# A change to a kernel

A Trainium2 kernel in raw Bass. Each change is traced through the code before it is run; then its result is given, and at the end why.

## The inputs

The reference program's inputs, by name, type and shape:

~~~text
x: float32 [4, 512, 512]
ctx_1024: float32 [4, 512, 256]
L0_xattn_Wq: float32 [512, 512]
L0_xattn_bq: float32 [512]
L0_xattn_Wk: float32 [256, 512]
L0_xattn_bk: float32 [512]
L0_xattn_Wv: float32 [256, 512]
L0_xattn_bv: float32 [512]
L0_xattn_Wkv_dca: float32 [256, 1024]
L0_xattn_bkv_dca: float32 [1024]
L0_xattn_qn_w: float32 [32]
L0_xattn_qn_b: float32 [32]
L0_xattn_kn_w: float32 [32]
L0_xattn_kn_b: float32 [32]
L0_xattn_kn_dca_w: float32 [32]
L0_xattn_kn_dca_b: float32 [32]
L0_xattn_Wo: float32 [512, 512]
L0_xattn_bo: float32 [512]
L0_ffn_Wr: float32 [512, 7]
L0_ffn_br: float32 [7]
L0_ffn_gate_bias: float32 [7]
L0_ffn_Wup: float32 [7, 512, 512]
L0_ffn_bup: float32 [7, 512]
L0_ffn_Wgate: float32 [7, 512, 512]
L0_ffn_bgate: float32 [7, 512]
L0_ffn_Wdown: float32 [7, 512, 512]
L0_ffn_bdown: float32 [7, 512]
L0_ffn_Wsu: float32 [512, 512]
L0_ffn_bsu: float32 [512]
L0_ffn_Wsg: float32 [512, 512]
L0_ffn_bsg: float32 [512]
L0_ffn_Wsd: float32 [512, 512]
L0_ffn_bsd: float32 [512]
~~~

## The kernel

This version passes the check below. Parts that the changes do not touch are left out, as marked.

~~~python
from contextlib import ExitStack
import numpy as np
import concourse.bass as bass
from concourse import mybir
F32 = mybir.dt.float32
F16 = mybir.dt.float16
BF16 = mybir.dt.bfloat16
I32 = mybir.dt.int32
U32 = mybir.dt.uint32
ALU = mybir.AluOpType
ACT = mybir.ActivationFunctionType
AX = mybir.AxisListType
ds = bass.ds
P = 128
B = 4
S = 512
D = 512
C = 256
H = 16
HD = D // H
NDCA = 16
NMAIN = S - NDCA
TB = S // P
NT = B * TB
KD = D // P
KC = C // P
CH = D // P
E = 7
NM = 3
TOP = 2
NBLK = (B * S * TOP + E * (P - 1)) // P
NSLOT = NBLK * P
NFIRST = 8
NBASE = 4
WS = 16.0
QS = 32.0
LN_EPS = 1e-5
HEAD_EPS = 1e-6
VSEG = 5
PAIR = 2
UNROLL = 4
E_EARLY = 2
# ... lines 43 to 48 stand in the diff
        return
    eng.wait_ge(sem, value)
class Map:
    def __init__(self, nc, base, limit):
        self.nc, self.at, self.limit = nc, base, limit
    def __call__(self, name, shape, dt):
        size = int(np.prod(shape[1:])) * (2 if dt in (F16, BF16) else 4)
        t = self.nc.alloc_sbuf_tensor_at(name, shape, dt, offset=self.at)
        self.at += -(-size // 32) * 32
        assert self.at <= self.limit, (name, self.at, self.limit)
        return t
def build(nc, t, out, upto=99, dbg=None):
    ctx = ExitStack()
    mine = []
    def sem(name):
        mine.append(nc.alloc_semaphore(name=name))
        return mine[-1]
    def end_stage():
        nc.clear_and_free_semaphores(mine)
        nc.all_engine_barrier()
        mine.clear()
    def dram(name, shape, dt):
        return nc.dram_tensor(name, shape, dt, kind="Internal").ap()
    with ctx:
        q_dram = dram("q_dram", (3, B * D, S), F16)
        k_dram = dram("k_dram", (3, B * D, S), F16)
        x1_dram = dram("x1_dram", (B * S, D), F32)
        xT_dram = dram("xT_dram", (P, B // 2 * KD * 2 * S), F16)
        xs_dram = dram("xs_dram", (NSLOT, D), F32)
        ys_dram = dram("ys_dram", (NSLOT, D), F32)
        W_BYTES = E * NM * 2 * KD * D * 2
        PER_E = W_BYTES // E
        w_exp = nc.alloc_sbuf_tensor_at("w_exp", [P, 2 * E, NM, 2, KD // 2, D], F16, offset=SBUF_LO)
        late_sb = Map(nc, SBUF_LO + 2 * PER_E, SBUF_LO + 3 * PER_E)
        xT_late = late_sb("xT_late", [P, B // 2, KD, 2, S], F16)
        of_first = late_sb("of_first", [P, NBASE, D], F32)
        LATE_AT = late_sb.at
        V_BYTES = B * H * VSEG * HD * 4
        O_BYTES = B * KD * 2 * S * 2
        CONST = 2848 + 256 + 2 * HD * 4 + 2 * 32
        const = Map(nc, SBUF_HI - CONST, SBUF_HI)
        ident = const("ident", [P, P], F32)
        ident_b = const("ident_b", [P, P], BF16)
        ones = const("ones", [P, 2, HD], F32)
        m_main = const("m_main", [P, 1], F32)
        m_dca = const("m_dca", [P, 1], F32)
        slot = const("slot", [P, TOP, NT], I32)
        prob = const("prob", [P, TOP, NT], F32)
        pmat = const("pmat", [P, NT, 3, E + 1], F32)
        blk_k = const("blk_k", [P, NBLK], I32)
        blk_w = const("blk_w", [P, NBLK], I32)
        ws_tile = const("ws_tile", [P, 1], F32)
        seen = const("seen", [P, 1], F32)
        b_up = const("b_up", [P, KD], F32)
        b_gate = const("b_gate", [P, KD], F32)
        AUX_AT = SBUF_HI - CONST - 4096
        bias = nc.alloc_sbuf_tensor_at("bias", [P, 2, D], F32, offset=AUX_AT)
        WO_AT = SBUF_HI - CONST - 2 * KD * D * 2
        wo = nc.alloc_sbuf_tensor_at("wo", [P, 2, KD, D], F16, offset=WO_AT)
        V_AT = (WO_AT - V_BYTES) // 32 * 32
        v_all = nc.alloc_sbuf_tensor_at("v_all", [P, VSEG, B * H, HD], F32, offset=V_AT)
        O_AT = V_AT - O_BYTES
        oT_all = nc.alloc_sbuf_tensor_at("oT_all", [P, B, KD, 2, S], F16, offset=O_AT)
        zero = nc.alloc_sbuf_tensor_at("zero", [P, D], F32, offset=O_AT + (B - 1) * KD * 2 * S * 2)
        half_sb = Map(nc, SBUF_LO, V_AT)
        q_st = half_sb("q_st", [P, 2, 2, CH, PAIR * P], F16)
        k_st = half_sb("k_st", [P, 2, 2, CH, PAIR * P], F16)
        HALVES_AT = half_sb.at
        STK_AT = SBUF_LO + E_EARLY * PER_E
        stk_sb = Map(nc, STK_AT, STK_AT + 2 * SLOTS * S * 2)
        q_stk = stk_sb("q_stk", [P, SLOTS, S], F16)
        k_stk = stk_sb("k_stk", [P, SLOTS, S], F16)
        A_RAW_AT = stk_sb.at
        a_raw = nc.alloc_sbuf_tensor_at("a_raw", [P, 2, D], F32, offset=A_RAW_AT)
        late_heads = Map(nc, O_AT + (B - 1) * KD * 2 * S * 2 + 2 * S * 2, O_AT + O_BYTES)
        q_hi = late_heads("q_hi", [P, 2, S], F16)
        k_hi = late_heads("k_hi", [P, 2, S], F16)
        nm = nc.alloc_sbuf_tensor_at("nm", [P, TB, HEAD_GROUP, HD], BF16, offset=O_AT - P * TB * 2)
        w_names = ("L0_ffn_Wup", "L0_ffn_Wgate", "L0_ffn_Wdown")
        s_dram = [t[n].rearrange("(k p) n -> p k n", p=P) for n in ("L0_ffn_Wsu", "L0_ffn_Wsg", "L0_ffn_Wsd")]
# ... lines 129 to 179 left out
def project(nc, t, sem, g_):
# ... lines 181 to 233 left out
    with ExitStack() as ps:
# ... lines 235 to 253 left out
        def store(sp, b, j):
# ... lines 255 to 257 left out
            slot = j // PAIR
            for buf, dst, hi, lo, done in ((q_st, q_dram, "q_h", "q_l", st_q), (k_st, k_dram, "k_h", "k_l", st_k)):
                sp.wait_ge(s[hi], g + 1)
                sp.wait_ge(s[lo], g + 1)
                for r, part in enumerate((0, 0, 1) if dst is q_dram else (0, 1, 0)):
                    d = dst[r, ds(b * D, D), slot * PAIR * P:(slot + 1) * PAIR * P]
                    sp.dma_start(d.rearrange("(c p) t -> p c t", p=P), buf[:, slot, part]).then_inc(done[slot], 16)
# ... lines 265 to 732 left out
def attend(nc, t, sem, g_):
# ... lines 734 to 751 left out
    names = """m_mm mrow t_mm exp sum_1 sums_mm d_mm v_mm dca_mm d_seen d_rec rec_main rec_dca o_main o_dca o_sum o_hi o_lo"""
# ... lines 753 to 757 left out
    with ExitStack() as ps:
# ... lines 759 to 765 left out
        def probs(n, k):
# ... lines 767 to 800 left out
        def _(pool):
# ... lines 802 to 804 left out
            def p_sums(w):
                at_least(pool, s["sums_mm"], (w - SUMS) // G + 1)
                pool.wait_ge(s["exp"], TB * w + 2)
                pool.tensor_tensor(p_sum[:, w % SUMS, :], probs(w, 0), probs(w, 1), ALU.add).then_inc(s["sum_1"], 1)
# ... lines 809 to 834 left out
        def _(act):
# ... lines 836 to 840 left out
            def exps(w, k):
# ... lines 842 to 848 left out
                act.activation(probs(w, k), psT[:, k % 2], ACT.Exp, scale=SCALE / (QS * QS)).then_inc(s["exp"], 1)
# ... lines 850 to 928 left out
        def _(pe):
# ... lines 930 to 943 left out
            def scores_t(w, k):
# ... lines 945 to 947 left out
                at_least(pe, s["exp"], TB * w + k - 1)
# ... lines 949 to 959 left out
            def third_sums(gr):
                pe.wait_ge(s["exp"], TB * (gr * G + G - 1) + 3)
                four(psX, lambda n: ones[:, 0, :], gr, lambda n: probs(n, 2), False, False)
            def last_sums(gr):
                pe.wait_ge(s["exp"], TB * (gr * G + G))
                four(psX, lambda n: ones[:, 1, :], gr, lambda n: probs(n, TB - 1), False, True).then_inc(s["d_mm"], 1)
            def values(gr, k):
                if k == 0:
                    at_least(pe, s["o_main"], gr)
                pe.wait_ge(s["exp"], TB * (gr * G + G - 1) + k + 1)
                four(psO, lambda n: v_all[:, k, n, :], gr, lambda n: probs(n, k), k == 0, k == TB - 1).then_inc(s["v_mm"], 1)
            def dca(gr):
                pe.wait_ge(s["d_seen"], gr + 1)
                four(psX, lambda n: v_all[:, TB, n, :], gr, lambda n: probs(n, TB - 1), True, True).then_inc(s["dca_mm"], 1)
# ... lines 974 to 983 left out
                    values(gr, 2)
                if h == 5:
                    dca(gr)
                if h == 6:
                    values(gr, 3)
            for p in range(PERIODS):
                for h in range(2 * TB):
                    if h == 1 and scored(p) and p:
                        scores(p, 1)
                    if h == 2 * TB - 1 and scored(p):
                        max_rows(p)
                    if h == 2 * TB - 1 and scored(p + 1):
                        scores(p + 1, 0)
                    if scored(p - 2):
                        chunk(p - 2, h)
                    if scored(p - 1):
                        scores_t(G * (p - 1) + h // 2, 2 * (h % 2))
                        scores_t(G * (p - 1) + h // 2, 2 * (h % 2) + 1)
                    if h == 2 and scored(p):
                        scores(p, 2)
                    if h == 2 and scored(p - 2):
                        third_sums(p - 2)
                    if h == 4 and scored(p):
                        scores(p, 3)
def output(nc, t, sem, g_):
    w_exp, ident, oT_all, wo, slot, prob, pmat, blk_k, blk_w, b_up, b_gate = (
        g_[k] for k in "w_exp ident oT_all wo slot prob pmat blk_k blk_w b_up b_gate".split())
    low = Map(nc, SBUF_LO + E_EARLY * g_["PER_E"], g_["O_AT"])
    xn2 = low("xn2", [P, NT, D], F32)
    XT_AT = low.at
    xT_all = low("xT_all", [P, B, KD, 2, S], F16)
    nT = low("nT", [P, KD, P], F32)
    logits = low("logits", [P, NT, E], F32)
    R = [P, NT, E]
    br = low("br", [P, E], F32)
    gb = low("gb", [P, E], F32)
    tri = low("tri", [P, P], F32)
    ones = low("ones_r", [P, P], F32)
    ramp_i = low("ramp_i", [P, E], I32)
    ramp = low("ramp", [P, E], F32)
    bidx_i = low("bidx_i", [P, NBLK], I32)
    bidx = low("bidx", [P, NBLK], F32)
    lg, bg, eq, cand, prod, member, within, tile_n, scan_a, scan_b, place = (
        low("r_" + n, R, F32) for n in "lg bg eq cand prod member within tile_n scan_a scan_b place".split())
    oh = [low(f"oh{k}", R, F32) for k in range(TOP)]
    top = low("top", [P, NT], F32)
    sel = low("sel_l", [P, TOP, NT], F32)
    mx = low("r_mx", [P, NT], F32)
    ex = low("r_ex", [P, TOP, NT], F32)
    den = low("r_den", [P, NT], F32)
    ph16 = low("ph16", [P, NT, E + 1], F16)
    cnt_i = low("cnt_i", [P, E], I32)
    nblk = low("nblk", [P, E], F32)
    cum_a = low("cum_a", [P, E], F32)
    cum_b = low("cum_b", [P, E], F32)
    base = low("base", [P, E], F32)
    slot_f = low("slot_f", [P, TOP, NT], F32)
    cmpb = low("cmpb", [P, NBLK, E - 1], F32)
    blk_f = low("blk_f", [P, NBLK], F32)
    wrap = low("wrap", [P, NBLK], F32)
    mid = Map(nc, g_["O_AT"], g_["V_AT"])
    XT = KD * 2 * S * 2
    again = [Map(nc, XT_AT + b * XT, XT_AT + (b + 1) * XT) for b in range(3)]
    u = [mid("f_u0", [P, KD, S], F32), again[0]("f_u1", [P, KD, S], F32)]
    uT = [mid("f_uT0", [P, KD, 2, S], F16), again[2]("f_uT1", [P, KD, 2, S], F16)]
    g = mid("f_g", [P, KD, S], F32)
    gT = [mid("f_gT0", [P, KD, 2, S], F16), again[1]("f_gT1", [P, KD, 2, S], F16)]
    sb = Map(nc, g_["V_AT"], g_["WO_AT"])
    wr = sb("wr", [P, KD, E], F32)
    bo = sb("bo", [P, D], F32)
    x_in = sb("o_x", [P, 3, D], F32)
    x1 = sb("o_x1", [P, 3, D], F32)
    x1_again = sb("o_x1_again", [P, 3, D], F32)
    y = sb("o_y", [P, 2, D], F32)
    st = sb("o_st", [P, 2, 6], F32)
    st_seen = sb("o_st_seen", [P, 1], F32)
    mv = sb("o_mv", [P, 2, 2], F32)
    ve = sb("o_ve", [P, 2, 1], F32)
    sd = sb("o_sd", [P, 2, 1], F32)
    rs = sb("o_rs", [P, 2, 1], F32)
# ... lines 1064 to 1070 stand in the diff
    xT_st = [sem("o_xT_stored0"), sem("o_xT_stored1")]
# ... lines 1072 to 1077 stand in the diff
    def over_experts(x):
        return x.unsqueeze(2).broadcast_to(R)
    with ExitStack() as ps:
        def bank(name):
            return ps.enter_context(nc.psum_tensor(name, [P, 512], F32))
        psY = [bank("o_psY0"), bank("o_psY1")]
        psN = [bank("o_psN0"), bank("o_psN1")]
        psE = [bank("o_psE0"), bank("o_psE1")]
        psR, psW = bank("o_psR"), bank("o_psW")
        ring = psE + psY + psN
        block = ps.enter_context(nc.Block())
        def nth_chunk(kind, grp, c):
            return KD * ORDER.index((kind, grp)) + c
        def chunk_bank(kind, grp, c):
            return ring[nth_chunk(kind, grp, c) % len(ring)]
        @block.sync
        def _(sp):
            x_rows = t["x"].rearrange("b s d -> (b s) d")
            def load(n):
                at_least(sp, s["x1_r"], n - 2)
                sp.dma_start(x_in[:, n % 3], x_rows[n * P:(n + 1) * P, :]).then_inc(x_ld[n % 3], 16)
            load(1)
            load(2)
            sp.dma_start(wr[:, :, :], t["L0_ffn_Wr"].rearrange("(k p) n -> p k n", p=P)).then_inc(s["r_loaded"], 16)
            sp.dma_start(br[:, :], t["L0_ffn_br"].partition_broadcast(P)).then_inc(s["br_loaded"], 16)
            sp.dma_start(gb[:, :], t["L0_ffn_gate_bias"].partition_broadcast(P)).then_inc(s["br_loaded"], 16)
            sp.dma_start(b_up[:, :], t["L0_ffn_bsu"].rearrange("(c p) -> p c", p=P), allow_slow_non_contiguous=True).then_inc(s["col_loaded"], 16)
            sp.dma_start(b_gate[:, :], t["L0_ffn_bsg"].rearrange("(c p) -> p c", p=P), allow_slow_non_contiguous=True).then_inc(s["col_loaded"], 16)
            for n in range(NT + 1):
                if n < NT:
                    sp.wait_ge(s["x1_r"], n + 1)
                    sp.dma_start(g_["x1_dram"][n * P:(n + 1) * P, :], x1[:, n % 3]).then_inc(x1_st[n % 3], 16)
                if n + 3 < NT:
                    load(n + 3)
            def again(m):
                sp.wait_ge(x1_st[m % 3], 16 * (m // 3 + 1))
                at_least(sp, s["d_r"], m - 2)
                sp.dma_start(x1_again[:, m % 3], g_["x1_dram"][m * P:(m + 1) * P, :]).then_inc(again_ld[m % 3], 16)
            for m in range(3):
                again(m)
            for b in range(B // 2, B):
                sp.wait_ge(s["xT_l"], TB * (b + 1))
                sp.dma_start(g_["xT_dram"][:, (b - B // 2) * KD * 2 * S:(b - B // 2 + 1) * KD * 2 * S],
                             xT_all[:, b, :, :, :].rearrange("p k x s -> p (k x s)")).then_inc(xT_st[b - B // 2], 16)
            for m in range(NFIRST):
                sp.wait_ge(s["d_r"], m + 1)
                sp.dma_start(g_["x1_dram"][m * P:(m + 1) * P, :], y[:, m % 2]).then_inc(y_st[m % 2], 16)
                if m + 3 < NFIRST:
                    again(m + 3)
            for k in range(3):
                sp.wait_ge(x1_st[k], 16 * ((NT - 1 - k) // 3 + 1))
            for q in xT_st:
                sp.wait_ge(q, 16)
            for q in y_st:
                sp.wait_ge(q, 8 * NFIRST)
        @block.gpsimd
        def _(pool):
            pool.wait_ge(g_["x0_loaded"], 16)
            pool.wait_ge(g_["bo_loaded"], 16)
            pool.tensor_tensor(x_in[:, 0], g_["a_raw"][:, 0, :], g_["a_raw"][:, 1, :], ALU.add).then_inc(s["xb_r"], 1)
            pool.memset(tri[:, :], 1.0).then_inc(s["const0"], 1)
            pool.memset(ones[:, :], 1.0).then_inc(s["const1"], 1)
            pool.iota(ramp_i[:, :], pattern=[[-1, E]], base=E, channel_multiplier=0).then_inc(s["iota"], 1)
            pool.iota(bidx_i[:, :], pattern=[[1, NBLK]], base=0, channel_multiplier=0).then_inc(s["iota"], 1)
            pool.wait_ge(s["const0"], 1)
            pool.affine_select(out=tri[:, :], in_=tri[:, :], compare_op=ALU.is_ge, fill=0.0, base=-1,
                               pattern=[[1, P]], channel_multiplier=-1).then_inc(s["const1"], 1)
            for n in range(1, NT):
                if n == 1:
                    pool.wait_ge(s["bo_copied"], 1)
                pool.wait_ge(x_ld[n % 3], 16 * (n // 3 + (n % 3 > 0)))
                pool.tensor_tensor(x_in[:, n % 3], x_in[:, n % 3], bo[:, :], ALU.add).then_inc(s["xb_r"], 1)
            pool.wait_ge(g_["xs_zeroed"], 16 * NBLK)
            pool.wait_ge(s["xn_r"], NT)
# ... lines 1152 to 1160 stand in the diff
            act.activation(bo[:, :], g_["a_raw"][:, 1, :], ACT.Copy).then_inc(s["bo_copied"], 1)
            act.activation(sqrt_first[:, :], ident[:, 0:1], ACT.Sqrt)
            def turned(n):
                act.wait_ge(s["nT_t"], n + 1)
                at_least(act, s["r_mm"], n)
                act.activation(nT[:, :, :], psN[n % 2][:, :].rearrange("p (k n) -> p k n", n=P), ACT.Copy).then_inc(s["nT_c"], 1)
                act.activation(xT_all[:, n // TB, :, 0, n % TB * P:(n % TB + 1) * P], psN[n % 2][:, :].rearrange("p (k n) -> p k n", n=P),
                               ACT.Copy).then_inc(s["xT_h"], 1)
            for n in range(NT + 2):
                if n >= 2:
                    turned(n - 2)
                if n < NT:
                    act.wait_ge(s["veps"], n + 1)
                    act.activation(sd[:, n % 2], ve[:, n % 2], ACT.Sqrt).then_inc(s["sd_r"], 1)
            def up(grp, c):
                act.wait_ge(s["u_mm"], KD * grp + c + 1)
                if grp and c == 0:
                    act.wait_ge(xT_st[0], 16)
                act.activation(u[grp][:, c, :], chunk_bank("u", grp, c)[:, :], ACT.Identity, scale=1.0 / WS, bias=b_up[:, c:c + 1]).then_inc(s["u_r"], 1)
                act.wait_ge(s["u_r"], KD * grp + c + 1)
                act.activation(uT[grp][:, c, 0, :], u[grp][:, c, :], ACT.Copy).then_inc(s["u_h"], 1)
            def gate(grp, c):
                act.wait_ge(s["g_mm"], KD * grp + c + 1)
                at_least(act, s["g_l"], KD * (grp - 1) + c + 1)
                act.activation(g[:, c, :], chunk_bank("g", grp, c)[:, :], ACT.Silu, scale=1.0 / WS, bias=b_gate[:, c:c + 1]).then_inc(s["silu"], 1)
            def gated_hi(grp, c):
                act.wait_ge(s["g_r"], KD * grp + c + 1)
                act.activation(gT[grp][:, c, 0, :], g[:, c, :], ACT.Copy).then_inc(s["g_h"], 1)
            act.wait_ge(s["col_loaded"], 32)
            for c in range(KD):
                up(0, c)
            for c in range(KD):
                up(1, c)
            act.wait_ge(s["exp_in"], 1)
            act.activation(ex[:, :, :], sel[:, :, :], ACT.Exp).then_inc(s["exp"], 1)
            for grp in range(2):
                for c in range(KD):
                    gate(grp, c)
                    if c:
                        gated_hi(grp, c - 1)
                gated_hi(grp, KD - 1)
        @block.vector
        def _(dve):
            n_links = [0]
            def link(ins):
                n_links[0] += 1
                ins.then_inc(dve_step, 1)
                dve.wait_ge(dve_step, n_links[0])
            def norm(n):
                dve.wait_ge(s["sd_r"], n + 1)
                dve.reciprocal(rs[:, n % 2], sd[:, n % 2]).then_inc(s["rs_r"], 1)
                dve.wait_ge(s["rs_r"], n + 1)
                dve.tensor_scalar(xn2[:, n, :], x1[:, n % 3], mv[:, n % 2, 0:1], rs[:, n % 2],
                                  ALU.subtract, ALU.mult).then_inc(s["xn_r"], 1)
            def residual(n):
                dve.wait_ge(s["y_mm"], n + 1)
                dve.wait_ge(s["xb_r"], n + 1)
                at_least(dve, x1_st[n % 3], 16 * (n // 3))
                dve.scalar_tensor_tensor(x1[:, n % 3], psY[n % 2][:, :], 1.0 / WS, x_in[:, n % 3], ALU.mult, ALU.add).then_inc(s["x1_r"], 1)
                dve.wait_ge(s["x1_r"], n + 1)
                dve.bn_stats(st[:, n % 2], x1[:, n % 3]).then_inc(s["stats"], 1)
                dve.wait_ge(s["stats"], n + 1)
                dve.tensor_copy(st_seen[:, :], st[:, n % 2, 0:1])
                dve.bn_aggr(mv[:, n % 2], st[:, n % 2]).then_inc(s["aggr"], 1)
                dve.wait_ge(s["aggr"], n + 1)
                dve.tensor_scalar(ve[:, n % 2], mv[:, n % 2, 1:2], LN_EPS, None, ALU.add).then_inc(s["veps"], 1)
            def turned_low(n):
                dve.wait_ge(s["xT_h"], n + 1)
                at = slice(n % TB * P, (n % TB + 1) * P)
                dve.tensor_tensor(xT_all[:, n // TB, :, 1, at], psN[n % 2][:, :].rearrange("p (k n) -> p k n", n=P),
                                  xT_all[:, n // TB, :, 0, at], ALU.subtract).then_inc(s["xT_l"], 1)
            for n in range(NT + 2):
                if n == TB:
                    dve.wait_ge(s["iota"], 2)
                    link(dve.tensor_copy(ramp[:, :], ramp_i[:, :]))
                    link(dve.tensor_copy(bidx[:, :], bidx_i[:, :]))
                    dve.wait_ge(s["bo_copied"], 1)
                if 1 <= n <= NT:
                    norm(n - 1)
                if n < NT:
# ... lines 1241 to 1275 left out
            dve.tensor_tensor(member[:, :, :], oh[0][:, :, :], oh[1][:, :, :], ALU.add).then_inc(s["member"], 1)
            up_low(0, 2)
            for k in range(TOP):
# ... lines 1279 to 1281 left out
            for k in range(TOP):
                link(dve.tensor_tensor(sel[:, k, :], sel[:, k, :], mx[:, :], ALU.subtract))
            dve.tensor_copy(den[:, :], mx[:, :]).then_inc(s["exp_in"], 1)
# ... lines 1285 to 1288 left out
            dve.wait_ge(s["prefix"], 1)
# ... lines 1290 to 1312 left out
            link(dve.tensor_tensor(place[:, :, :], within[:, :, :], incl[:, :, :], ALU.add))
            link(dve.tensor_tensor(place[:, :, :], place[:, :, :], tile_n[:, :, :], ALU.subtract))
            link(dve.scalar_tensor_tensor(place[:, :, :], over_tiles(base[:, :]), float(P), place[:, :, :], ALU.mult, ALU.add))
            for k in range(TOP):
                link(dve.tensor_tensor(prod[:, :, :], place[:, :, :], oh[k][:, :, :], ALU.mult))
                link(dve.tensor_reduce(slot_f[:, k, :], prod[:, :, :], AX.X, ALU.add))
            dve.tensor_copy(slot[:, :, :], slot_f[:, :, :]).then_inc(s["slots"], 1)
# ... lines 1320 to 1333 left out
            dve.wait_ge(s["exp"], 1)
            link(dve.tensor_tensor(den[:, :], ex[:, 0, :], ex[:, 1, :], ALU.add))
            link(dve.reciprocal(den[:, :], den[:, :]))
            for k in range(TOP):
# ... lines 1338 to 1356 left out
        def _(pe):
            def turn(n):
# ... lines 1359 to 1361 left out
                for c in range(KD):
                    ins = pe.transpose(psN[n % 2][:, c * P:(c + 1) * P], xn2[:, n, c * P:(c + 1) * P], ident[:, :])
# ... lines 1364 to 1379 left out
            def free(kind, grp, c):
                q = nth_chunk(kind, grp, c)
                before = q - len(ring)
                if before >= 0:
                    what, of = ORDER[before // KD]
                    pe.wait_ge(s[{"u": "u_r", "g": "silu", "d": "d_r"}[what]], KD * of + before % KD + 1)
# ... lines 1386 to 1414 left out
            def prefix():
                pe.wait_ge(s["const1"], 2)
                pe.wait_ge(s["member"], 1)
                m = member[:, :, :].rearrange("p n e -> p (n e)")
                pe.matmul(psW[:, 0:NT * E], tri[:, :], m, start=True, stop=True)
                pe.matmul(psW[:, NT * E:2 * NT * E], ones[:, :], m, start=True, stop=True).then_inc(s["prefix"], 1)
# ... lines 1421 to 1437 left out
            prefix()
# ... lines 1439 to 1446 left out
def routed(nc, t, sem, g_):
# ... lines 1448 to 1481 left out
    with ExitStack() as ps:
# ... lines 1483 to 1599 left out
        def _(pe):
# ... lines 1601 to 1615 left out
            def place(n):
                return pe.value_load(blk_w[0:1, ds(n, 1)], min_val=0, max_val=E - 1)
            def step(n, j, i):
                if live(n, 0):
                    k, w = turn(n), place(n)
# ... lines 1621 to 1624 left out
                if live(n, 2):
                    w2 = place(n - 2)
# ... lines 1627 to 1635 left out
                    at_least(pe, s["uT_l"], n)
                    transposes(psUT, u[:, j], s["uT_t"])
                if live(n, 2):
                    product(psY, gT[:, j], w2, 2, range(KD // 2, KD)).then_inc(s["y_mm"], 1)
                if live(n, -1):
                    pe.wait_ge(x_ld[(j + 1) % 2], (i + 1 if j == 0 else i + 2) * 16)
                    at_least(pe, s["xT_l"], n + 1)
                    transposes(psX, x_in[:, (j + 1) % 2], s["xT_t"])
                if live(n, 0):
                    pe.wait_ge(s["uT_l"], n + 1)
                    at_least(pe, s["g_in"], n)
                    product(psG, uT, w, 1).then_inc(s["g_mm"], 1)
            step(-1, 1, -1)
            run(pe, step)
def late(nc, t, sem, g_, out):
    w_exp, slot, prob, pmat, ident, xT, of, b_up, b_gate = (
        g_[k] for k in "w_exp slot prob pmat ident xT_late of_first b_up b_gate".split())
    GRP = (NT - NFIRST) // TB
    K3 = 3 * (E + 1)
    low = Map(nc, SBUF_LO, SBUF_LO + g_["PER_E"])
    yr0 = low("l_yr0", [P, 6, TOP, D], F32)
    sb = Map(nc, g_["LATE_AT"], g_["WO_AT"] + 2 * KD * D * 2)
    yr1 = sb("l_yr1", [P, NT - 6, TOP, D], F32)
    of_more = sb("l_of", [P, NT - NBASE, D], F32)
    u = sb("l_u", [P, GRP, KD, S], F32)
    uT = sb("l_uT", [P, GRP, KD, 2, S], F16)
    g = sb("l_g", [P, KD, S], F32)
    gT = sb("l_gT", [P, GRP, KD, 2, S], F16)
    bd_raw = sb("bd_raw", [K3, D], F32)
    bd_16 = sb("bd_16", [K3, D], F32)
    bd_hi = sb("bd_hi", [K3, D], F16)
    bd = sb("bd", [P, D], F16)
    low3 = sb("low3", [K3, 1], F32)
    pT = sb("pT", [P, NT, P], F16)
    names = """u_mm u_r u_h u_l g_mm silu g_r g_h g_l d_mm d_r
        d_loaded low3 zero3 bd0 bd1 pT_t pT_c acc0 acc1 p_mm p_r stored"""
    s = {n: sem("l_" + n) for n in names.split()}
    ready = [sem(f"l_gathered{m}") for m in range(NT // 2)]
    base_ld = [sem(f"l_base_loaded{q}") for q in range(NT // NBASE - 1)]
    ORDER = (("u", 0), ("u", 1), ("g", 0), ("g", 1), ("d", 0), ("d", 1))
    def yr(m, k):
        return yr0[:, m, k, :] if m < 6 else yr1[:, m - 6, k, :]
    def row(m):
        return of[:, m, :] if m < NBASE else of_more[:, m - NBASE, :]
    with ExitStack() as ps:
        def bank(name):
            return ps.enter_context(nc.psum_tensor("l_" + name, [P, 512], F32))
        ring = [bank(f"ps{k}") for k in range(6)]
        psP = [bank("psP0"), bank("psP1")]
        block = ps.enter_context(nc.Block())
        def nth_chunk(kind, grp, c):
            return KD * ORDER.index((kind, grp)) + c
        def chunk_bank(kind, grp, c):
            return ring[nth_chunk(kind, grp, c) % len(ring)]
        def rows_of(dr, m):
            return dr[m * P:(m + 1) * P, :]
        @block.sync
        def _(sp):
            for q in range(1, NT // NBASE):
                sp.dma_start(of_more[:, (q - 1) * NBASE:q * NBASE, :],
                             g_["x1_dram"][q * NBASE * P:(q + 1) * NBASE * P, :].rearrange("(n p) d -> p n d", p=P)).then_inc(base_ld[q - 1], 16)
            out_rows = out.rearrange("b s d -> (b s) d")
            def store(m):
                if m < NFIRST:
                    sp.wait_ge(s["p_r"], m + 1)
                else:
                    sp.wait_ge(s["d_r"], m - NFIRST + 1)
                sp.dma_start(rows_of(out_rows, m), row(m)).then_inc(s["stored"], 16)
            for m in range(TB):
                store(m)
            for j in range(TB):
                store(TB + j)
                store(NFIRST + j)
            for j in range(TB):
                store(NFIRST + TB + j)
            sp.wait_ge(s["stored"], 16 * NT)
        @block.gpsimd
        def _(pool):
            pool.memset(low3[:, :], -1.0).then_inc(s["low3"], 1)
            pool.wait_ge(s["low3"], 1)
# ... lines 1716 to 1724 stand in the diff
                act.dma_start(bd_raw[r * (E + 1):r * (E + 1) + E, :], t["L0_ffn_bdown"]).then_inc(s["d_loaded"], 16)
                act.dma_start(bd_raw[r * (E + 1) + E:(r + 1) * (E + 1), :],
                              t["L0_ffn_bsd"].rearrange("(o n) -> o n", o=1)).then_inc(s["d_loaded"], 16)
            def up(grp, c):
                act.wait_ge(s["u_mm"], KD * grp + c + 1)
                act.activation(u[:, grp, c, :], chunk_bank("u", grp, c)[:, :], ACT.Identity, scale=1.0 / WS, bias=b_up[:, c:c + 1]).then_inc(s["u_r"], 1)
                act.wait_ge(s["u_r"], KD * grp + c + 1)
                act.activation(uT[:, grp, c, 0, :], u[:, grp, c, :], ACT.Copy).then_inc(s["u_h"], 1)
            def gate(grp, c):
                act.wait_ge(s["g_mm"], KD * grp + c + 1)
                at_least(act, s["g_l"], KD * (grp - 1) + c + 1)
                act.activation(g[:, c, :], chunk_bank("g", grp, c)[:, :], ACT.Silu, scale=1.0 / WS, bias=b_gate[:, c:c + 1]).then_inc(s["silu"], 1)
            def gated_hi(grp, c):
                act.wait_ge(s["g_r"], KD * grp + c + 1)
                act.activation(gT[:, grp, c, 0, :], g[:, c, :], ACT.Copy).then_inc(s["g_h"], 1)
            def turned_probs(q):
                act.wait_ge(s["pT_t"], q + 1)
                if q == 0:
                    act.wait_ge(s["zero3"], 2)
                act.activation(pT[0:K3, 4 * q:4 * q + 4, :].rearrange("p n t -> p (n t)"), psP[q % 2][0:K3, :], ACT.Copy).then_inc(s["pT_c"], 1)
            up(0, 0)
            up(0, 1)
            up(0, 2)
            act.wait_ge(s["d_loaded"], 16 * 6)
            act.activation(bd_hi[:, :], bd_raw[:, :], ACT.Copy, scale=WS).then_inc(s["bd0"], 1)
            act.activation(bd_16[:, :], bd_raw[:, :], ACT.Copy, scale=WS).then_inc(s["bd0"], 1)
            up(0, 3)
            turned_probs(0)
            turned_probs(1)
            up(1, 0)
            up(1, 1)
            turned_probs(2)
            turned_probs(3)
            up(1, 2)
            up(1, 3)
            for grp in range(GRP):
                for c in range(KD):
                    gate(grp, c)
                    if c:
                        gated_hi(grp, c - 1)
                gated_hi(grp, KD - 1)
        @block.vector
        def _(dve):
            def up_low(grp, c):
                dve.wait_ge(s["u_h"], KD * grp + c + 1)
                dve.tensor_tensor(uT[:, grp, c, 1, :], u[:, grp, c, :], uT[:, grp, c, 0, :], ALU.subtract).then_inc(s["u_l"], 1)
            def gated(grp, c):
                dve.wait_ge(s["silu"], KD * grp + c + 1)
                dve.tensor_tensor(g[:, c, :], g[:, c, :], u[:, grp, c, :], ALU.mult).then_inc(s["g_r"], 1)
            def gated_low(grp, c):
# ... lines 1775 to 1781 stand in the diff
                    dve.scalar_tensor_tensor(row(m), yr(m, k), prob[:, k, m:m + 1], row(m), ALU.mult, ALU.add).then_inc(s[done], 1)
                    dve.wait_ge(s[done], m + 1)
            def total(m, src, done):
                dve.scalar_tensor_tensor(row(m), src[:, :], 1.0 / WS, row(m), ALU.mult, ALU.add).then_inc(done, 1)
            def first_total(m):
                dve.wait_ge(s["p_mm"], m + 1)
                total(m, psP[m % 2], s["p_r"])
            def down(grp, j):
                dve.wait_ge(s["d_mm"], TB * grp + j + 1)
                total(NFIRST + TB * grp + j, chunk_bank("d", grp, j), s["d_r"])
            dve.memset(bd[:, :], 0.0).then_inc(s["zero3"], 1)
            dve.memset(pT[:, :, :], 0.0).then_inc(s["zero3"], 1)
            for c in range(KD):
                up_low(0, c)
            dve.wait_ge(s["bd0"], 2)
            dve.wait_ge(s["low3"], 2)
            dve.wait_ge(s["zero3"], 2)
            dve.scalar_tensor_tensor(bd[0:K3, :], bd_hi[:, :], low3[:, :], bd_16[:, :], ALU.mult, ALU.add).then_inc(s["bd1"], 1)
            for c in range(KD):
                up_low(1, c)
                gathered(c)
            for c in range(KD):
                gated(0, c)
                if c:
                    gated_low(0, c - 1)
                gathered(TB + c)
            gated_low(0, KD - 1)
            for c in range(KD):
                gated(1, c)
                if c:
                    gated_low(1, c - 1)
                first_total(c)
            gated_low(1, KD - 1)
            for j in range(TB):
                gathered(NFIRST + j)
                first_total(TB + j)
                down(0, j)
            for j in range(TB):
                gathered(NFIRST + TB + j)
                down(1, j)
        @block.tensor
        def _(pe):
            def free(kind, grp, c):
                before = nth_chunk(kind, grp, c) - len(ring)
                if before >= 0:
                    what, of_grp = ORDER[before // KD]
                    pe.wait_ge(s[{"u": "u_r", "g": "silu", "d": "d_r"}[what]], KD * of_grp + before % KD + 1)
            def weight(m, y, q):
                return w_exp[:, 2 + q // 2, m, y, q % 2, :]
            def product(dst, terms):
                for i, (a, b) in enumerate(terms):
                    ins = pe.matmul(dst[:, :], a, b, start=(i == 0), stop=(i == len(terms) - 1))
                return ins
            def up(grp, c):
                free("u", grp, c)
                at = slice(c * P, (c + 1) * P)
                product(chunk_bank("u", grp, c), [(weight(0, y, q)[:, at], xT[:, grp, q, x, :]) for q in range(KD)
                                                  for x, y in ((0, 0), (1, 0), (0, 1))]).then_inc(s["u_mm"], 1)
            def gate(grp, c):
                free("g", grp, c)
                pe.wait_ge(s["u_l"], KD * grp + KD)
                at = slice(c * P, (c + 1) * P)
                product(chunk_bank("g", grp, c), [(weight(1, y, q)[:, at], uT[:, grp, q, x, :]) for q in range(KD)
                                                  for x, y in ((0, 0), (1, 0), (0, 1))]).then_inc(s["g_mm"], 1)
            def down(grp, j):
                free("d", grp, j)
                pe.wait_ge(s["g_l"], KD * grp + KD)
                at = slice(j * P, (j + 1) * P)
                product(chunk_bank("d", grp, j), [(pT[:, NFIRST + TB * grp + j, :], bd[:, :])] + [
                    (gT[:, grp, q, x, at], weight(2, y, q)) for q in range(KD)
                    for x, y in ((0, 0), (1, 0), (0, 1))]).then_inc(s["d_mm"], 1)
            def turn_probs(q):
                at_least(pe, s["pT_c"], q - 1)
                for c in range(4):
                    ins = pe.transpose(psP[q % 2][0:K3, c * P:(c + 1) * P], pmat[:, 4 * q + c, :, :].rearrange("p a e -> p (a e)"), ident[:, :])
                ins.then_inc(s["pT_t"], 1)
            def first_bias(m):
                if m == 0:
                    pe.wait_ge(s["pT_c"], NT // 4)
                    pe.wait_ge(s["bd1"], 1)
# ... lines 1862 to 1899 left out
~~~

## The check

Each version is built for the chip and then run in the instruction-level simulator with its race detector on. The run must end, and the outputs must be finite and agree with the reference within bounds. A version can fail by a data race, a semaphore race, a deadlock, NaN or inf, wrong values, a read of memory that it has not written, or a refusal by the build. The simulator fills memory that was never written with NaN and refuses most reads of bytes that still belong to an earlier tile.

## Change 1, to the kernel above

~~~diff
--- before.py
+++ after.py
@@ -43,6 +43,7 @@
 HEAD_GROUP = 4
 SLOTS = HEAD_GROUP
 MAX_EARLY = 2
+IN_FLIGHT = 4
 SBUF_LO, SBUF_HI = 16512, 229344
 def at_least(eng, sem, value):
     if isinstance(value, int) and value <= 0:
@@ -1064,7 +1065,7 @@
     sqrt_first = sb("sqrt_first", [P, 1], F32)
     names = """r_loaded bo_copied br_loaded col_loaded xb_r y_mm x1_r stats aggr veps sd_r rs_r xn_r nT_t nT_c r_mm logit
         xT_h xT_l u_mm u_r u_h u_l g_mm silu g_r g_h g_l d_mm d_r
-        const0 const1 iota member prefix exp_in exp slots probs scattered"""
+        const0 const1 iota member prefix exp_in exp slots probs"""
     s = {n: sem("o_" + n) for n in names.split()}
     x_ld = [sem(f"o_x_loaded{k}") for k in range(3)]
     x1_st = [sem(f"o_x1_stored{k}") for k in range(3)]
@@ -1072,6 +1073,7 @@
     again_ld = [sem(f"o_x1_again_loaded{k}") for k in range(3)]
     y_st = [sem("o_y_stored0"), sem("o_y_stored1")]
     dve_step = sem("o_dve_step")
+    scattered = [sem(f"o_scattered{k}") for k in range(IN_FLIGHT)]
     ORDER = (("u", 0), ("u", 1), ("g", 0), ("g", 1), ("d", 0), ("d", 1))
     def over_tiles(x):
         return x.unsqueeze(1).broadcast_to(R)
@@ -1152,9 +1154,13 @@
             pool.wait_ge(s["slots"], 1)
             for k in range(TOP):
                 for n in range(NT):
+                    place = NT * k + n
+                    landed = scattered[place % IN_FLIGHT]
+                    at_least(pool, landed, 16 * (place // IN_FLIGHT))
                     pool.indirect_dma_start(g_["xs_dram"], bass.IndirectOffsetOnAxis(ap=slot[:, k, n:n + 1], axis=0),
-                                            xn2[:, n, :], None).then_inc(s["scattered"], 16)
-            pool.wait_ge(s["scattered"], 16 * TOP * NT)
+                                            xn2[:, n, :], None).then_inc(landed, 16)
+            for landed in scattered:
+                pool.wait_ge(landed, 16 * TOP * NT // IN_FLIGHT)
         @block.scalar
         def _(act):
             act.wait_ge(g_["bo_loaded"], 16)
@@ -1716,9 +1722,12 @@
             pool.affine_select(out=low3[:, :], in_=low3[:, :], compare_op=ALU.is_ge, fill=0.0, base=-2 * (E + 1),
                                pattern=[[0, 1]], channel_multiplier=1).then_inc(s["low3"], 1)
             for m in range(NT):
+                if m >= IN_FLIGHT // TOP:
+                    before = m - IN_FLIGHT // TOP
+                    pool.wait_ge(ready[before % len(ready)], 16 * TOP * (before // len(ready) + 1))
                 for k in range(TOP):
                     pool.indirect_dma_start(yr(m, k), None, g_["ys_dram"],
-                                            bass.IndirectOffsetOnAxis(ap=slot[:, k, m:m + 1], axis=0)).then_inc(ready[m // 2], 16)
+                                            bass.IndirectOffsetOnAxis(ap=slot[:, k, m:m + 1], axis=0)).then_inc(ready[m % len(ready)], 16)
         @block.scalar
         def _(act):
             for r in range(3):
@@ -1775,7 +1784,7 @@
                 dve.wait_ge(s["g_h"], KD * grp + c + 1)
                 dve.tensor_tensor(gT[:, grp, c, 1, :], g[:, c, :], gT[:, grp, c, 0, :], ALU.subtract).then_inc(s["g_l"], 1)
             def gathered(m):
-                dve.wait_ge(ready[m // 2], 16 * 2 * TOP)
+                dve.wait_ge(ready[m % len(ready)], 16 * TOP * (m // len(ready) + 1))
                 if m >= NBASE:
                     dve.wait_ge(base_ld[m // NBASE - 1], 16)
                 for k, done in enumerate(("acc0", "acc1")):
~~~

### Trace

1. The diff, hunk by hunk.
   - Hunk 1 adds the module constant `IN_FLIGHT = 4`.
   - Hunk 2 drops `scattered` from the names in `output`.
   - Hunk 3 adds a list `scattered` of four semaphores, `o_scattered0..3`.
   - Hunk 4 changes the pool's scatter loop: a local `place = NT * k + n`, a wait on `scattered[place % 4]`, the increment on the same semaphore, and a final wait on each of the four.
   - Hunk 5 changes the gather loop in `late`: a pool wait on `ready[before % 8]`, and the increment moves from `ready[m // 2]` to `ready[m % 8]`.
   - Hunk 6 changes the DVE wait in `gathered(m)` to match. No buffer, shape or bank is changed.

2. Names. `S = 512`, `P = 128`, so `TB = 4` and `NT = 16`. `IN_FLIGHT` sits at module level and is visible in both `output` and `late`. Does the new local `place` damage the tensor `place = low("r_" + n, ...)`? The assignment is inside the pool's own `_`, so it binds there only. Every line of that function, from `pool.wait_ge(g_["x0_loaded"], 16)` to the last wait, is printed and none uses `place` as a tensor. The DVE lines such as `place[:, :, :]` are in another function and still see the tensor. `s["scattered"]` had two printed uses and both are replaced; a further use in a left-out line cannot be seen.

3. Semaphore supply. `output` now has 17 + 13 + 9 = 39 named ones, then 3 + 3 + 2 + 3 + 2 + 1 = 14 in lists, then 4: 57. Before it was 54. The Trainium skill's overview gives 256 per NeuronCore. The `mine` list is cleared at each `end_stage`, and the new four are made through `sem(...)`, so they enter that list. The total with long-lived ones is not formable, but growth is 3.

4. Scatter loop, first trips. k = 0, n = 0..3: `place` 0..3, `place // 4` is 0, and `at_least` returns on value 0. Each DMA adds 16 to its own semaphore. n = 4: wait `scattered[0]` >= 16. Only DMA 0 has incremented it, so 16 is that DMA's full count. The DMA page of the Trainium skill says that only the full 16 means the data landed and that two DMAs in flight on one semaphore can fill each other's count. Here the next user of semaphore 0 is issued only after the earlier one has reached its full value, so at most one DMA per semaphore is in flight.

5. Middle and last. k = 1, n = 0: `place` 16, wait `scattered[0]` >= 64; DMAs 0, 4, 8, 12 have given 64. Last: `place` 31, wait `scattered[3]` >= 112; places 3, 7, ..., 27 are seven DMAs, giving 112. After it, 128. The final wait is 16 * 2 * 16 // 4 = 128 on each, and each has 8 DMAs, so 128 is reached and nothing is left in flight at the end of the block.

6. Does the throttled pool starve another engine in `output`? Its increments for others, `xb_r`, `const1` and `iota`, all come before the scatters. The new waits depend only on DMAs already issued by the same queue, which need only `slots`, `xn_r` and `xs_zeroed`, waited on earlier. No cycle arises. `xn2` and `slot` are read until the final wait, which still covers all 32 DMAs before the pool leaves the block.

7. Gather loop. `ready` has `NT // 2` = 8 semaphores; `IN_FLIGHT // TOP` = 2.
   - m = 0, 1: no wait; two DMAs each on `ready[0]` and `ready[1]`.
   - m = 2: before = 0, wait `ready[0]` >= 32. Two DMAs of 16 each make 32, so both have landed.
   - m = 8: before = 6, wait `ready[6]` >= 32; then increments go to `ready[0]`.
   - m = 10: before = 8, wait `ready[0]` >= 64: two DMAs from m = 0 and two from m = 8.
   - m = 15: before = 13, wait `ready[5]` >= 64, given by m = 5 and m = 13.
   
   Every value is reachable from DMAs already issued, and the pool waits on no DVE semaphore.

8. Can the DVE wait be met by the wrong increments? `gathered(0)` waits `ready[0]` >= 32, while m = 8 later adds to the same semaphore. m = 8 is issued after the pool passed `ready[0]` >= 32 at m = 2, so the first 32 come from m = 0 alone. For m = 7, the second user is m = 15, and the pool waited `ready[7]` >= 32 at m = 9. For m = 6 that wait is at m = 8, before m = 14. So 32 identifies the pair m < 8 in each case.

9. Could the DVE be late, finding 64 already there? The wait is "at least" and the semaphore only rises in this stage, so a late DVE passes correctly. The destination `yr(m, k)` differs for each m, `yr0` for m < 6 and `yr1[:, m - 6]` above, so running ahead overwrites nothing. An increment unordered with a lower wait but ordered after the increments that satisfy it does not change what that wait proves.

10. Second half. `gathered(8)` waits `ready[0]` >= 64. All contributors are m = 0 (32) and m = 8 (32), with no third user, so 64 means both DMAs of m = 8 have landed. The same holds to `gathered(15)` on `ready[7]`. The DVE calls `gathered` for 0..3, 4..7, 8..11, 12..15, each m once, so by its last wait all eight semaphores were seen at 64. The end of the stage clears nothing that a DMA can still raise.

11. The other waits of `gathered` are unchanged: `base_ld[m // NBASE - 1]` and the chain on `acc0`, `acc1`. The `low3` work comes before the gathers, so `bd1` and the PE behind it are not held back by the new pool waits.

12. The pool's added neighbours are plain semaphore waits; the indirect DMAs keep their operands and remain on GpSimd, the engine the skill names for indirect transfers. The riskiest new access is the DVE read of `yr(m, k)` for m < 8 on a semaphore shared with m + 8. It is closed by `pool.wait_ge(ready[before % len(ready)], 16 * TOP * (before // len(ready) + 1))`, which puts the full count of m before any increment of m + 8. No fault was found on the printed lines; the forecast is a pass.

Verdict before the run: it passes the check (chance of passing: 93 in 100).

### Result

The version passed the check. It also gave the right result on a Trainium2 chip.

## Why change 1 passed

A near version failed with a semaphore race:

~~~text
SemaphoreRace: Pool (I-6480) waits for semaphore $176 o_scattered >= 16, which can be met by Pool (I-6468) (incremented it to 16) and also by Pool (I-6477) (incremented it to 64): on hardware the wait may pass after either.
~~~

From that version to this one:

~~~diff
--- before.py
+++ after.py
@@ -1066,5 +1066,5 @@
     names = """r_loaded bo_copied br_loaded col_loaded xb_r y_mm x1_r stats aggr veps sd_r rs_r xn_r nT_t nT_c r_mm logit
         xT_h xT_l u_mm u_r u_h u_l g_mm silu g_r g_h g_l d_mm d_r
-        const0 const1 iota member prefix exp_in exp slots probs scattered"""
+        const0 const1 iota member prefix exp_in exp slots probs"""
     s = {n: sem("o_" + n) for n in names.split()}
     x_ld = [sem(f"o_x_loaded{k}") for k in range(3)]
@@ -1074,4 +1074,5 @@
     y_st = [sem("o_y_stored0"), sem("o_y_stored1")]
     dve_step = sem("o_dve_step")
+    scattered = [sem(f"o_scattered{k}") for k in range(IN_FLIGHT)]
     ORDER = (("u", 0), ("u", 1), ("g", 0), ("g", 1), ("d", 0), ("d", 1))
     def over_tiles(x):
@@ -1154,8 +1155,11 @@
             for k in range(TOP):
                 for n in range(NT):
-                    at_least(pool, s["scattered"], 16 * (NT * k + n - IN_FLIGHT + 1))
+                    place = NT * k + n
+                    landed = scattered[place % IN_FLIGHT]
+                    at_least(pool, landed, 16 * (place // IN_FLIGHT))
                     pool.indirect_dma_start(g_["xs_dram"], bass.IndirectOffsetOnAxis(ap=slot[:, k, n:n + 1], axis=0),
-                                            xn2[:, n, :], None).then_inc(s["scattered"], 16)
-            pool.wait_ge(s["scattered"], 16 * TOP * NT)
+                                            xn2[:, n, :], None).then_inc(landed, 16)
+            for landed in scattered:
+                pool.wait_ge(landed, 16 * TOP * NT // IN_FLIGHT)
         @block.scalar
         def _(act):
~~~

The easiest place to break is the new limit on scatters in flight. Indirect DMAs issued by the pool may land in any order. The DMA page says that only the full 16 of a DMA means its data landed, and that two DMAs in flight on one semaphore can fill each other's count.

The near version kept one semaphore and waited `16 * (NT * k + n - IN_FLIGHT + 1)`. Its first real wait, at k = 0, n = 4, is >= 16 with four DMAs outstanding. The message names that threshold and two increments that can meet it: one to 16, and one to 64, likely the first and fourth DMA.

Here `landed = scattered[place % IN_FLIGHT]` and `at_least(pool, landed, 16 * (place // IN_FLIGHT))` allow one DMA in flight per semaphore. Place 4 waits for 16 on `scattered[0]`, which only place 0 has raised. The last, place 31, waits for 112, and each semaphore ends at 128.

In `late` the two gathers of one m share `ready[m % len(ready)]`, but each wait asks for both, 32 or 64. The pool passes `ready[0]` >= 32 at m = 2, before m = 8 adds to it. The near version differs only in the scatter, so its run tests no variant of the gather. The rule comes from the DMA page and the message.

The trace in hindsight. The forecast was right. Step 4 decided it: at place 4 the value 16 on `scattered[0]` can come from DMA 0 alone, and the later user is issued after that full count. Steps 8 and 10 did the same for the gathers, where 32 identifies m < 8 and 64 identifies m + 8. Recounted: 57 semaphores against 54 before, 64 at place 16, 112 at place 31, 128 at the end, `ready[5]` >= 64 at m = 15. Step 2 left open a further use of `s["scattered"]` in unprinted lines; since the name is gone from `s`, the successful build settles that. Step 3 could not form the semaphore total, and the build settles that it fits.

To carry over. When a change limits how many DMAs are in flight, check each intermediate wait: its threshold must need every increment on that semaphore that is ordered neither after the wait nor after the increments it counts, as with one semaphore per slot reused only after its full count.
